# A change to a kernel

A Trainium2 kernel in raw Bass. Each change is traced through the code before it is run; then its result is given, and at the end why.

## The inputs

From the reference program:

~~~python
kernel_name = 'mk_conv_preact_d2_conv_nchw256_r2_3f93f1'
~~~

The reference program's inputs, by name, type and shape:

~~~text
x: float32 [2, 128, 32, 32]
L0_conv_Wq: float32 [8, 16, 16]
L0_conv_bq: float32 [8, 16]
L0_conv_Wk: float32 [8, 16, 16]
L0_conv_bk: float32 [8, 16]
L0_conv_Wv: float32 [8, 16, 16]
L0_conv_bv: float32 [8, 16]
L0_conv_Wp: float32 [8, 16, 16]
L0_conv_bp: float32 [8, 16]
L1_conv_conv_w: float32 [128, 1, 7, 7]
L1_conv_conv_b: float32 [128]
L1_conv_ln_g: float32 [128]
L1_conv_ln_b: float32 [128]
L1_conv_w1: float32 [128, 512]
L1_conv_b1: float32 [512]
L1_conv_w2: float32 [512, 128]
L1_conv_b2: float32 [128]
~~~

## The kernel

This version passes the check below. Parts that the changes do not touch are left out, as marked.

~~~python
from contextlib import ExitStack
import concourse.bass as bass
from concourse import mybir
F32 = mybir.dt.float32
BF16 = mybir.dt.bfloat16
F32R = mybir.dt.float32r
ACT = mybir.ActivationFunctionType
ALU = mybir.AluOpType
AX = mybir.AxisListType
P = 128
B = 2
HEADS, D = 8, 16
SIDE = 32
N = SIDE * SIDE
T = B * HEADS
NT = N // P
HALF = N // 2
PARTS = 2
TERMS = 3
# ... lines 20 to 26 stand in the diff
VW = 32
PR = 4
KS = 7
PAD = KS // 2
WIDE = SIDE + 2 * PAD
PADDED = WIDE * WIDE
SHIFTS = 4
CG = P // SHIFTS
# ... lines 35 to 40 left out
DVE_TAPS = (14, 12)
# ... lines 42 to 44 left out
POOL_TAPS = tuple(KS * KS - PE_TAPS[b] - DVE_TAPS[b] for b in range(B))
PIECES = ((0, 0, N), (1, 0, HALF), (1, HALF, N))
OUTPUTS = PIECES[:-1] + ((1, HALF, HALF + N // 4), (1, HALF + N // 4, N))
TOP = SIDE // 2 + PAD
GN_EPS = 1e-5
# ... lines 50 to 52 left out
C_SOON = V_B1 + FC
(C_WV, C_WP, C_ID, C_CENTRE, C_MEAN, C_ONES, C_MASK) = range(C_SOON, C_SOON + 7 * P, P)
C_TAPS = C_MASK + CG
C_CONV = C_TAPS + TAPS
C_END = C_CONV + KS * KS
# ... lines 58 to 84 stand in the diff
        def sem(name):
            return ctx.enter_context(nc.semaphore(name))
        xs = sb("xs", [P, B, N])
        xn = sb("xn", [P, B, N])
        w = sb("w", [P, C_END])
        bv = sb("bv", [P, 1])
        bout = sb("bout", [P, 1])
        hl = sb("hl", [P, B, 2, PARTS, N], F32R)
        qs = sb("qs", [P, CELLS * N], F32R)
        ks = sb("ks", [P, CELLS * N], F32R)
        minus = sb("minus", [PARTS, N])
        yc2 = sb("yc2", [P, B, N])
        diag = sb("diag", [P, N])
        va = sb("va", [P, T * NT * VW])
        pr = sb("pr", [P, PR, N])
        mx = sb("mx", [P, 2, NT])
        mparts = sb("mparts", [P, 2, PARTS * NT], F32R)
        mrows = sb("mrows", [PARTS * NT, 2, P], F32R)
        u = sb("u", [P, 2, 2 * P])
        rden = sb("rden", [P, 2, 4, 2])
        ot = sb("ot", [P, NT, T * D])
        oc = sb("oc", [P, B, N])
        x1 = xs
# ... lines 108 to 110 left out
        gn_tiles = [[sb(f"gn{k}_{n}", [P, m]) for n, m in (("stats", 12), ("chan", 2), ("dev", 1), ("spread", 1),
                                                           ("vareps", 1), ("rstd", 1), ("mean", 1))]
                    for k in range(2 * B)]
        variance = sb("variance", [P, len(PIECES), N // 4])
# ... lines 115 to 118 left out
        loaded = sb("loaded", [P, 1])
        warm = sb("warm", [P, HALF], BF16)
        b1s = sb("b1s", [P, FC])
        w1s = sb("w1s", [P, HID])
        w1g = sb("w1g", [P, HID])
# ... lines 124 to 134 stand in the diff
        acc_pool = spare[:, 2 * N:3 * N]
        product = spare[:, 3 * N:4 * N]
        products = [product, acc[1]]
        y = [xn[:, b, :] for b in range(B)]
        yc = [yc2[:, b, :] for b in range(B)]
        sq = y
        yn = yc2
        hid = [halves[0].rearrange("p (f n) -> p f n", f=FC), pr]
        fin = [oc[:, b, :] for b in range(B)]
        lower = ps[:, 4:6, :].rearrange("p a n -> p (a n)")
        upper = ps[:, 6:8, :].rearrange("p a n -> p (a n)")
        projected = [sm, [lower, upper]]
        conv_out = sm[0]
        centred = sm[1]
        mlp_out = lower
        def var_out(k):
            return sm[0][:, 0:quarter(k)] if k == 0 else pv[:, P * k:P * k + quarter(k)]
        def scale_out(k):
            return sm[1] if k == 0 else mi
        def quarter(k):
            return (PIECES[k][2] - PIECES[k][1]) // 4
        def tiles(k):
# ... lines 157 to 162 stand in the diff
        ones = w[:, C_ONES:C_ONES + P]
        def vec(c, n=1):
            return w[:, c:c + n]
        def image(tile):
            return tile.rearrange("p (a c) -> p a c", c=SIDE)
        def window(k, tap):
            _, lo, hi = PIECES[k]
# ... lines 170 to 175 left out
        def S(name, b=None):
            full = name if b is None else f"{name}_{b}"
            if full not in made:
                made[full] = sem(full)
            return made[full]
        s_ready = sem("s_ready")
        max_done = sem("max_done")
        m_step = sem("m_step")
        mt_ready = sem("mt_ready")
        mt_done = sem("mt_done")
        s_mrow = [sem(f"s_mrow{r}") for r in range(2)]
        st_ready = sem("st_ready")
        exp_done = sem("exp_done")
        pv_done = sem("pv_done")
        u_ready = sem("u_ready")
        ot_ready = sem("ot_ready")
# ... lines 192 to 199 stand in the diff
                v.wait_ge(*arrived(c))
                nc.vector.bn_stats(stats[:, 6 * c:6 * c + 6],
                                   source[:, c * HALF:(c + 1) * HALF]).then_inc(S("gn_stats"), 1)
            v.wait_ge(S("gn_stats"), 2 * n + 2)
            nc.vector.bn_aggr(chan[:, :], stats[:, :]).then_inc(S("gn_chan"), 1)
        def gn_spread(v, n):
# ... lines 206 to 212 stand in the diff
            nc.vector.scalar_tensor_tensor(out=spread[:, :], in0=dev[:, :], scalar=dev[:, 0:1], in1=chan[:, 1:2],
# ... lines 214 to 220 stand in the diff
            v.wait_ge(S("gn_rstd"), n + 1)
            if len(dest.shape) == 2:
                nc.vector.tensor_scalar(dest, source, mean[:, 0:1], rs[:, 0:1],
                                        ALU.subtract, ALU.mult).then_inc(done, 1)
            else:
                for c in range(2):
                    rows = slice(c * SIDE // 2, (c + 1) * SIDE // 2)
                    nc.vector.tensor_scalar(dest[:, rows, :], image(source)[:, rows, :], mean[:, 0:1], rs[:, 0:1],
# ... lines 229 to 239 stand in the diff
            g.wait_ge(S("gn_ve"), n + 1)
            nc.gpsimd.tensor_tensor(rs[:, :], ve[:, :], power[:, 0:1], ALU.pow).then_inc(S("gn_rstd"), 1)
        def stack(queue, i, t, n):
            order, dst = ((Q_ORDER, qs), (K_ORDER, ks))[i]
            queue.wait_ge(S(f"part{i}{n}", t // HEADS), 1)
            h = t % HEADS
            for g in range(TERMS):
                if order[g] == n:
                    queue.dma_start(
                        dst[rows_of(t) + g * D:rows_of(t) + (g + 1) * D, cell_of(t):cell_of(t) + N].bitcast(F32),
                        hl[h * D:(h + 1) * D, t // HEADS, i, n, :].bitcast(F32)).then_inc(S("stack", t), 16)
        @block.sync
        def _(sp):
            for c in range(2):
                cols = slice(c * HALF, (c + 1) * HALF)
                sp.dma_start(xs[:, 0, cols], x[0][:, cols]).then_inc(S(f"x_half{c}"), 16)
            sp.dma_start(w[:, 0:C_SOON], wpack[:, 0:C_SOON]).then_inc(S("w_soon"), 16)
            sp.dma_start(xs[:, 1, :], x[1]).then_inc(S("x_1"), 16)
            sp.dma_start(w[:, C_SOON:C_END], wpack[:, C_SOON:C_END]).then_inc(S("w"), 16)
            sp.dma_start(bv[:, :], bvrow.rearrange("a p -> p a")).then_inc(S("bv"), 16)
            for t in range(2):
                for n in range(PARTS):
                    stack(sp, 0, t, n)
            sp.wait_ge(S("minus"), 1)
            for r in range(2):
                sp.dma_start(
                    ks[r * GROUP_ROWS + STACK:r * GROUP_ROWS + ROWS, :].bitcast(F32).rearrange("p (a n) -> p a n", n=N),
                    minus[:, :].rearrange("p (a n) -> p a n", a=1).broadcast_to([PARTS, CELLS, N]))\
                    .then_inc(S("kones"), 16)
            for t in range(2, 4):
                for n in range(PARTS):
                    stack(sp, 0, t, n)
                    stack(sp, 1, t, n)
            sp.dma_start(w1s[:, :], w1).then_inc(S("w12"), 16)
            sp.dma_start(w2s[:, :, :], w2.rearrange("(f p) c -> p f c", p=P)).then_inc(S("w12"), 16)
            def row_max(s):
                sp.wait_ge(mt_done, s + 1)
                sp.dma_start(qs[rows_of(s) + STACK:rows_of(s) + ROWS, cell_of(s):cell_of(s) + N].bitcast(F32)
# ... lines 278 to 284 stand in the diff
            def replicate(b):
                ends = (0, TOP * WIDE, (SIDE + PE_ROWS[b] - 1) * WIDE)
                for h in range(2):
                    lo, hi = ends[h], ends[h + 1]
                    sp.wait_ge(S("xpad", b), h + 1)
                    sp.dma_start(pad_dram[b, :, lo + h * (SHIFTS - 1):hi + SHIFTS - 1],
                                 xpad[:, lo + h * (SHIFTS - 1):hi + SHIFTS - 1]).then_inc(S(f"pad_sent{h}", b), 16)
                for h in range(2):
                    lo, hi = ends[h], ends[h + 1]
                    sp.wait_ge(S(f"pad_sent{h}", b), 16)
                    if b:
                        sp.wait_ge(S("conv0", b - 1), 1)
                        sp.wait_ge(S("conv1", b - 1), 1)
                    for s in range(SHIFTS):
                        sp.dma_start(xr[s * CG:(s + 1) * CG, :, lo:hi],
# ... lines 300 to 302 left out
            for t in range(1, T):
                row_max(t)
                if t + 3 < T:
                    next_stack(t + 3)
                if t == FINISH + 3:
                    replicate(0)
            replicate(1)
            for k, (b, lo, hi) in enumerate(OUTPUTS):
                sp.wait_ge(S("fin"), k + 1)
                sp.dma_start(out[b][:, lo:hi], fin[b][:, lo:hi]).then_inc(S("out"), 16)
            sp.wait_ge(S("out"), 16 * len(OUTPUTS))
        @block.gpsimd
        def _(g):
# ... lines 316 to 320 left out
            nc.gpsimd.memset(va[:, :].rearrange("p (t v) -> p t v", v=VW)[:, :, D:D + 1], 1.0).then_inc(S("va0"), 1)
# ... lines 322 to 326 left out
            def split_max(s):
                r = s % 2
                if s >= 2:
                    g.wait_ge(mt_ready, s - 1)
                g.wait_ge(max_done, NT * s + NT)
                high, low = (mparts[:, r, n * NT:(n + 1) * NT] for n in range(PARTS))
                nc.gpsimd.tensor_copy(high, mx[:, r, :]).then_inc(m_step, 1)
                g.wait_ge(m_step, 2 * s + 1)
                nc.gpsimd.tensor_tensor(low, mx[:, r, :], high, ALU.subtract).then_inc(m_step, 1)
# ... lines 336 to 350 left out
            nc.gpsimd.tensor_scalar(w1g[:, :], w1s[:, :], vec(V_G), 0.0, ALU.mult, ALU.add).then_inc(S("w1g"), 1)
            def conv_taps(lo, hi):
                for k in range(lo, min(hi, POOL_TAPS[0])):
# ... lines 354 to 364 left out
                    else:
# ... lines 366 to 369 left out
                        nc.gpsimd.tensor_tensor(acc_pool, acc_pool, product, ALU.add).then_inc(S("pool_tap", 0), 1)
# ... lines 371 to 387 left out
            g.wait_ge(S("stack", T - 1), 16 * 2 * TERMS)
# ... lines 389 to 401 left out
        def _(a):
            a.wait_ge(S("power"), 2)
            nc.scalar.activation(loaded[:, :], zeros[:, 0:1], ACT.Exp).then_inc(S("loaded"), 1)
            a.wait_ge(S("w_soon"), 16)
            a.wait_ge(S("va0"), 2)
            def values(b):
                a.wait_ge(S("projv", b), 1)
                for c in range(2):
                    for j in range(4):
                        last = nc.scalar.activation(
                            va[:, :].rearrange("p (t j v) -> p j t v", j=NT, v=VW)
                            [:, 4 * c + j, b * HEADS:(b + 1) * HEADS, 0:D],
                            st[c][:, j * P:(j + 1) * P].rearrange("p (h d) -> p h d", d=D), ACT.Copy)
                last.then_inc(S("va", b), 1)
            for i in range(2):
                a.wait_ge(S(f"proj{i}", 0), 1)
                nc.scalar.activation(hl[:, 0, i, 0, :], sm[i], ACT.Identity, bias=vec(V_BQ + i))\
                    .then_inc(S(f"part{i}0", 0), 1)
            for t in range(2):
                for n in range(PARTS):
                    stack(nc.scalar, 1, t, n)
            values(0)
            for i in range(2):
                a.wait_ge(S(f"proj{i}", 1), 1)
                nc.scalar.activation(hl[:, 1, i, 0, :], projected[1][i], ACT.Identity, bias=vec(V_BQ + i))\
                    .then_inc(S(f"part{i}0", 1), 1)
                nc.scalar.activation(hl[:, 1, i, 1, :].bitcast(F32), projected[1][i], ACT.Identity, bias=vec(V_BQ + i))\
                    .then_inc(S(f"copied{i}"), 1)
            values(1)
            def copy_max(s):
# ... lines 432 to 438 stand in the diff
                    a.wait_ge(ot_ready, t - 1)
                nc.scalar.activation(u[:, t % 2, :], pv[:, 0:2 * P], ACT.Copy).then_inc(u_ready, 1)
            def head(t, also={}):
                for j in range(NT):
                    n = NT * t + j
                    for c in range(2):
# ... lines 445 to 464 stand in the diff
                nc.scalar.activation(sq[b][:, lo:hi], centred[:, lo:hi], ACT.Square).then_inc(S("sq"), 1)
                nc.scalar.activation(yc[b][:, lo:hi], centred[:, lo:hi], ACT.Copy).then_inc(S("yc"), 1)
            def gelus(k, first=0, end=FC):
                b, lo, hi = PIECES[k]
                for f in range(first, end):
                    a.wait_ge(S("hid"), FC * k + f + 1)
                    a.wait_ge(S("b1"), 1)
                    nc.scalar.activation(hid[b][:, f, lo:hi], sm[f % 2][:, lo:hi], ACT.Gelu,
                                         bias=b1s[:, f:f + 1]).then_inc(S("gelu"), 1)
            def first_products(lo, hi):
                for m in range(lo, min(hi, POOL_TAPS[0] - ALONE)):
# ... lines 476 to 478 left out
                    nc.scalar.activation(image(products[m % 2]), window(0, tap), ACT.Copy, scale=weight(tap))\
                        .then_inc(S("act_product", 0), 1)
            def half_products(h, lo, hi):
                for k in range(lo, min(hi, POOL_TAPS[1])):
# ... lines 483 to 485 left out
                    if k == 0:
                        dest = acc_pool[:, h * HALF:(h + 1) * HALF]
                    else:
                        m = (POOL_TAPS[1] - 1) * h + k - 1
                        if m >= 2:
                            a.wait_ge(S("pool_tap", 1), m - 1)
                        dest = product[:, m % 2 * HALF:(m % 2 + 1) * HALF]
                    nc.scalar.activation(image(dest), window(1 + h, tap), ACT.Copy, scale=weight(tap))\
                        .then_inc(S("act_product", 1), 1)
            head(T - 2, {j: lambda m=j - 1: first_products(m, m + 1) for j in range(1, NT)})
            head(T - 1, {3: lambda: ln_square(0)})
            copy_u(T - 1)
            a.wait_ge(S("ot_T", 1), 1)
            nc.scalar.activation(oc[:, 1, 0:HALF], lower[:, 0:HALF], ACT.Copy).then_inc(S("oc", 1), 1)
            gelus(0)
            half_products(0, 0, POOL_TAPS[1])
            half_products(1, 0, 5)
            ln_square(1)
            half_products(1, 5, POOL_TAPS[1])
            gelus(1, 0, 2)
            ln_square(2)
# ... lines 507 to 509 left out
        def _(v):
            def low_part(i):
                v.wait_ge(S(f"proj{i}", 0), 1)
                v.wait_ge(S(f"part{i}0", 0), 1)
                nc.vector.scalar_tensor_tensor(out=hl[:, 0, i, 1, :], in0=sm[i], scalar=vec(V_BQ + i),
                                               in1=hl[:, 0, i, 0, :].bitcast(F32), op0=ALU.add, op1=ALU.subtract)\
                    .then_inc(S(f"part{i}1", 0), 1)
            gn_stats(v, 0, xs[:, 0, :], lambda c: (S(f"x_half{c}"), 16))
            gn_spread(v, 0)
            gn_vareps(v, 0)
            gn_apply(v, 0, xs[:, 0, :], xn[:, 0, :], S("xn", 0))
            gn_stats(v, 1, xs[:, 1, :], lambda c: (S("x_1"), 16))
            gn_spread(v, 1)
            v.wait_ge(S("w_soon"), 16)
            low_part(0)
            gn_vareps(v, 1)
            low_part(1)
            gn_apply(v, 1, xs[:, 1, :], xn[:, 1, :], S("xn", 1))
            v.wait_ge(S("value_bias"), 1)
            nc.vector.tensor_tensor(bout[:, :], mi[:, 2 * B:2 * B + 1], vec(V_BP), ALU.add).then_inc(S("bout"), 1)
            def maxima(s, i):
# ... lines 531 to 557 stand in the diff
                b, first, end = PIECES[k]
                before = DVE_TAPS[b] * (k - b)
                sums = image(acc[b][:, first:end])
                for n in range(lo, DVE_TAPS[b] if hi is None else min(hi, DVE_TAPS[b])):
                    tap = PE_TAPS[b] + n
                    if n == 0:
                        v.wait_ge(S("xpad", b), 2)
                        if b == 0:
                            v.wait_ge(S("stack", T - 1), 16 * 2 * TERMS)
                        nc.vector.tensor_scalar(sums, window(k, tap), weight(tap), vec(V_CB), ALU.mult, ALU.add)\
                            .then_inc(S("dve_tap", b), 1)
                    else:
                        v.wait_ge(S("dve_tap", b), before + n)
                        nc.vector.scalar_tensor_tensor(out=sums, in0=window(k, tap), scalar=weight(tap), in1=sums,
                                                       op0=ALU.mult, op1=ALU.add).then_inc(S("dve_tap", b), 1)
            def conv_sum(k):
# ... lines 574 to 576 left out
                nc.vector.tensor_tensor(acc[b][:, lo:hi], acc[b][:, lo:hi], acc_pool[:, lo:hi], ALU.add)\
                    .then_inc(S("acc"), 1)
                v.wait_ge(S("acc"), k + 1)
                v.wait_ge(S(f"conv{lo // HALF}", b), 1)
                v.wait_ge(S(f"conv{hi // HALF - 1}", b), 1)
                nc.vector.tensor_tensor(y[b][:, lo:hi], conv_out[:, lo:hi], acc[b][:, lo:hi], ALU.add)\
                    .then_inc(S("y"), 1)
            def ln_copy(k):
                v.wait_ge(S("ln_var"), k + 1)
                nc.vector.tensor_copy(variance[:, k, 0:quarter(k)], var_out(k)).then_inc(S("ln_row"), 1)
            def ln_eps(k):
                v.wait_ge(S("ln_turned"), k + 1)
                nc.vector.tensor_scalar(vareps[:, k, 0:tiles(k)], var_turned(k), LN_EPS, None, ALU.add)\
                    .then_inc(S("ln_ve"), 1)
            def ln_diag(k):
# ... lines 592 to 594 left out
                nc.vector.tensor_tensor(
                    diag[:, 0:tiles(k) * P].rearrange("p (i c) -> p i c", c=P),
                    ident.rearrange("p (a c) -> p a c", a=1).broadcast_to([P, tiles(k), P]),
                    rstd[:, k, 0:tiles(k)].rearrange("p (i a) -> p i a", a=1).broadcast_to([P, tiles(k), P]), ALU.mult)\
# ... lines 599 to 603 left out
                nc.vector.tensor_tensor(yn[:, b, lo:hi], yc[b][:, lo:hi], scale_out(k)[:, 0:hi - lo], ALU.mult)\
                    .then_inc(S("yn"), 1)
            def output(k):
                for b, lo, hi in OUTPUTS[k:] if k == len(PIECES) - 1 else OUTPUTS[k:k + 1]:
# ... lines 608 to 626 stand in the diff
            conv_taps(0, 3, 5)
            normalise(T - 3)
            conv_taps(0, 5)
            conv_sum(0)
            normalise(T - 2)
# ... lines 632 to 635 left out
            normalise(T - 1)
            v.wait_ge(S("ot_T", 1), 2)
            nc.vector.tensor_copy(oc[:, 1, HALF:N], lower[:, HALF:N]).then_inc(S("oc_low"), 1)
            for c in range(2):
                v.wait_ge(S("projp", 1), c + 1)
                cols = slice(c * HALF, (c + 1) * HALF)
                nc.vector.scalar_tensor_tensor(out=x1[:, 1, cols], in0=lower[:, cols], scalar=bout[:, 0:1],
                                               in1=xs[:, 1, cols], op0=ALU.add, op1=ALU.add).then_inc(S("x1", 1), 1)
            gn_stats(v, B + 1, x1[:, 1, :], lambda c: (S("x1", 1), c + 1))
            gn_spread(v, B + 1)
            gn_vareps(v, B + 1)
# ... lines 647 to 649 left out
            gn_apply(v, B + 1, x1[:, 1, :], inner, S("xpad", 1))
# ... lines 651 to 670 left out
        def _(t_):
            def project(b, i, lo=0, hi=2):
                t_.wait_ge(S("xn", b), 1)
                if b:
                    t_.wait_ge(S("va", 0), 1)
                    t_.wait_ge(S("gn_ve"), B)
                    t_.wait_ge(S("bout"), 1)
                for c in range(lo, hi):
                    last = nc.tensor.matmul(projected[b][i][:, c * HALF:(c + 1) * HALF], vec(C_WQ + i * P, P),
                                            xn[:, b, c * HALF:(c + 1) * HALF], start=True, stop=True)
                if hi == 2:
                    last.then_inc(S(f"proj{i}", b), 1)
            def project_v(b, lo, hi):
# ... lines 684 to 686 left out
                for j in range(lo, hi):
                    o = st[j // 4][:, (j % 4) * P:(j % 4 + 1) * P]
                    last = nc.tensor.matmul(o, xn[:, b, j * P:(j + 1) * P], vec(C_WV, P), start=True, stop=True)
                if hi == NT:
                    last.then_inc(S("projv", b), 1)
            def value_bias():
                t_.wait_ge(S("bv"), 16)
                t_.wait_ge(S("w"), 16)
                t_.wait_ge(S("gn_ve"), B)
                nc.tensor.matmul(mi[:, 2 * B:2 * B + 1], vec(C_WP, P), bv[:, :], start=True, stop=True)\
                    .then_inc(S("value_bias"), 1)
            def keep_busy(n):
                for _ in range(n):
# ... lines 700 to 703 left out
            gn_pe_mean(t_, 0)
            keep_busy(2)
            gn_pe_var(t_, 0)
            keep_busy(5)
            project(0, 0)
            gn_pe_mean(t_, 1)
# ... lines 710 to 727 stand in the diff
                if c == 1:
# ... lines 729 to 760 stand in the diff
                t, j = divmod(n, NT)
                if j == 0 and t:
                    t_.wait_ge(u_ready, t)
                t_.wait_ge(exp_done, 2 * n + 2)
                for q in range(4):
                    last = nc.tensor.matmul(pv[q * VW:(q + 1) * VW, 0:2 * P], va[:, n * VW:(n + 1) * VW],
# ... lines 767 to 818 stand in the diff
                    project_v(0, 4 * i - 4, 4 * i)
                if s == 0 and i in (3, 4, 5, 6):
# ... lines 821 to 837 stand in the diff
                for m in range(lo, hi):
                    dy, e = m // SPAN, m % SPAN
                    at = (dy + half * SIDE // 2) * WIDE + e * SHIFTS
                    for g in range(GROUPS):
                        rows = xr[:, g, at:at + SIDE // 2 * WIDE].rearrange("p (a c) -> p a c", c=WIDE)
                        last = nc.tensor.matmul(conv_out[g * CG:(g + 1) * CG, half * HALF:(half + 1) * HALF],
                                                wt[:, g * KS * SPAN + m, :], rows[:, :, 0:SIDE],
                                                start=(m == 0), stop=(m == PE_RUNS[b] - 1))
                if hi == PE_RUNS[b]:
                    last.then_inc(S(f"conv{half}", b), 1)
            def first_bias():
                t_.wait_ge(S("w12"), 32)
                t_.wait_ge(S("wt"), 1)
                t_.wait_ge(max_done, NT * T)
                for f in range(FC):
                    last = nc.tensor.matmul(sm[1][:, f:f + 1], w1s[:, f * P:(f + 1) * P], vec(V_B), start=True, stop=True)
                last.then_inc(S("lnb"), 1)
            def banks(k):
                _, lo, hi = PIECES[k]
                return [slice(c, c + HALF) for c in range(lo, hi, HALF)]
            def centre_out(k):
# ... lines 859 to 861 left out
                for cols in banks(k):
                    last = nc.tensor.matmul(centred[:, cols], centre, y[b][:, cols], start=True, stop=True)
                last.then_inc(S("centred"), 1)
            def ln_var(k):
                b, lo, _ = PIECES[k]
# ... lines 867 to 869 left out
                for q in range(4):
                    last = nc.tensor.matmul(var_out(k)[q * VW:(q + 1) * VW, :], w[:, C_MEAN:C_MEAN + VW],
                                            sq[b][:, lo + q * quarter(k):lo + (q + 1) * quarter(k)],
                                            start=True, stop=True)
                last.then_inc(S("ln_var"), 1)
            def ln_turn(k):
                t_.wait_ge(S("ln_row"), k + 1)
                for n in range(quarter(k) // P):
                    last = nc.tensor.matmul(var_turned(k).rearrange("p (q n) -> p q n", n=quarter(k) // P)[:, :, n],
                                            variance[:, k, n * P:(n + 1) * P], ident[:, 0:P:VW],
                                            start=True, stop=True)
                last.then_inc(S("ln_turned"), 1)
            def ln_scale(k):
                t_.wait_ge(S("diag"), k + 1)
                t_.wait_ge(*((S("yn"), 2) if k == 2 else (S("yc"), k + 1)))
                for c in range(len(banks(k))):
                    last = nc.tensor.matmul(scale_out(k)[:, c * HALF:(c + 1) * HALF], ones,
                                            diag[:, c * HALF:(c + 1) * HALF], start=True, stop=True)
                last.then_inc(S("scale"), 1)
            def mlp(k, f, c=None):
# ... lines 890 to 893 left out
                elif f >= 2:
                    t_.wait_ge(S("gelu"), FC * k + f - 1)
                for n, cols in enumerate(banks(k)):
                    if c is None or c == n:
                        last = nc.tensor.matmul(sm[f % 2][:, cols], w1g[:, f * P:(f + 1) * P],
                                                yn[:, b, cols], start=True, stop=True)
                if c != 0:
                    last.then_inc(S("hid"), 1)
            def mlp_down(k, f):
                b = PIECES[k][0]
                t_.wait_ge(S("gelu"), FC * k + f + 1)
                if f == 0:
                    if k:
                        t_.wait_ge(S("fin"), 1)
                    else:
                        t_.wait_ge(S("x1", 1), 2)
                for cols in banks(k):
                    last = nc.tensor.matmul(mlp_out[:, cols], w2s[:, f, :], hid[b][:, f, cols],
# ... lines 912 to 924 stand in the diff
                last = nc.tensor.transpose(lower[:, i * P:(i + 1) * P], ot[:, i, P:2 * P], ident)
                if i % (NT // 2) == NT // 2 - 1:
                    last.then_inc(S("ot_T", 1), 1)
            for c, done in enumerate((S("oc", 1), S("oc_low"))):
                t_.wait_ge(done, 1)
                nc.tensor.matmul(lower[:, c * HALF:(c + 1) * HALF], vec(C_WP, P), oc[:, 1, c * HALF:(c + 1) * HALF],
# ... lines 931 to 934 left out
            gn_pe_mean(t_, B + 1)
            mlp(0, 2, 1)
            gn_pe_var(t_, B + 1)
# ... lines 938 to 944 left out
            centre_out(1)
            conv(1, 1, 1, 3)
            ln_var(1)
# ... lines 948 to 972 left out
def kernel(**inputs):
# ... lines 974 to 976 left out
    def get(name):
        return np.ascontiguousarray(inputs[name])
# ... lines 979 to 1016 left out
~~~

## The check

Each version is built for the chip and then run in the instruction-level simulator with its race detector on. The run must end, and the outputs must be finite and agree with the reference within bounds. A version can fail by a data race, a semaphore race, a deadlock, NaN or inf, wrong values, a read of memory that it has not written, or a refusal by the build. The simulator fills memory that was never written with NaN and refuses most reads of bytes that still belong to an earlier tile.

## Change 1, to the kernel above

~~~diff
--- before.py
+++ after.py
@@ -20,7 +20,7 @@
 STACK = TERMS * D
 ROWS = STACK + PARTS
 GROUP_ROWS = 64
-CELLS = 2
+CELLS = 3
 Q_ORDER = (0, 0, 1)
 K_ORDER = (0, 1, 0)
 SCALE = float(D) ** -0.5
@@ -58,27 +58,36 @@
 FINISH = HEADS + 1
 OT_AT = 128
 LAG = 1
-GAP = 3
-def maxima_plan():
-    tiles = [(s, i) for s in range(T) for i in range(NT)]
+THIRD = T - 2
+OC_AT, PROJ_AT, MEAN_AT, VAR_AT = 1, 5, 5, 7
+def uses_of_sm():
+    tiles = [("max", s, i) for s in range(T) for i in range(NT)]
     first = [tiles.pop(0) for _ in range(2 * NT - LAG)]
-    counts = [[1] * NT for _ in range(T)]
-    for j in range(LAG, LAG + GAP):
-        counts[FINISH][j] = 0
-    for t in range(FINISH + 1, FINISH + 3):
-        counts[t][NT - 1] = 2
-    return first, [[[tiles.pop(0) for _ in range(n) if tiles] for n in head] for head in counts]
-def max_turn(t):
-    return 3 if t <= FINISH else 6 if t == FINISH + 1 else 5
-def u_turn(t):
-    return 5 if t <= FINISH else 3
+    first.insert(NT + 2, ("turn", -1))
+    plan = []
+    for t in range(T):
+        for j in range(NT):
+            step = [tiles.pop(0)] if tiles else []
+            if j == LAG + 2 and t < THIRD:
+                step.append(("turn", t))
+            if t == FINISH:
+                step += [("oc",)] * (j == OC_AT) + [("proj",)] * (j == PROJ_AT)
+            if t == FINISH + 1:
+                step += [("mean",)] * (j == MEAN_AT) + [("var",)] * (j == VAR_AT)
+            plan.append(step)
+    return first, plan
 def rows_of(t):
     return t // 2 % 2 * GROUP_ROWS
 def cell_of(t):
-    return t % 2 * N
+    return (t // 4 * 2 + t % 2) % CELLS * N
+def last_in_cell(t):
+    return max(s for s in range(t) if rows_of(s) == rows_of(t) and cell_of(s) == cell_of(t))
 def build(nc, x, wpack, bvrow, ones3, w1, w2, out):
     pad_dram = nc.dram_tensor("pad_dram", (B, P, PADDED + SHIFTS), F32, kind="Internal").ap()
-    first_tiles, plan = maxima_plan()
+    first_uses, plan = uses_of_sm()
+    order = first_uses + [use for step in plan for use in step]
+    half_of = {use: n % 2 for n, use in enumerate(order)}
+    previous = {use: order[n - 2] for n, use in enumerate(order) if n >= 2}
     with ExitStack() as ctx:
         def sb(name, shape, dt=F32):
             return ctx.enter_context(nc.sbuf_tensor(name, shape, dt))
@@ -124,11 +133,18 @@
         w2s = sb("w2s", [P, FC, P])
         ps = ctx.enter_context(nc.psum_tensor("ps", [P, 8, HALF], F32))
         sm = [ps[:, 2 * i:2 * i + 2, :].rearrange("p a n -> p (a n)") for i in range(2)]
-        st = [ps[:, 4 + i, :] for i in range(2)]
+        st = [ps[:, b, :] for b in (4, 5, 7)]
         pv = ps[:, 6, :]
         mi = ps[:, 7, :]
-        mt = mi[0:PARTS * NT, 0:P]
-        otp = mi[:, OT_AT:OT_AT + 2 * P].rearrange("p (k q v) -> p q k v", q=4, v=VW)
+        def mt_of(s):
+            where = sm[half_of["turn", s - 1]] if s <= THIRD else mi
+            return where[0:PARTS * NT, 0:P]
+        def ut_of(t):
+            if t + 1 < THIRD:
+                return sm[half_of["turn", t + 1]][:, HALF:HALF + 2 * P]
+            return mi[:, OT_AT:OT_AT + 2 * P]
+        def otp_of(t):
+            return ut_of(t).rearrange("p (k q v) -> p q k v", q=4, v=VW)
         halves = [hl[:, b, :, :, :].rearrange("p i r n -> p (i r n)").bitcast(F32) for b in range(B)]
         spare = halves[1]
         acc = [spare[:, b * N:(b + 1) * N] for b in range(B)]
@@ -157,6 +173,8 @@
             return (PIECES[k][2] - PIECES[k][1]) // P
         def var_turned(k):
             return sm[0][:, HALF:HALF + NT] if k == 0 else pv[:, 3 * P + NT * k:3 * P + NT * k + tiles(k)]
+        def st_of(h):
+            return st[h % 3] if h < 2 * NT * THIRD else st[h % 2]
         ident = w[:, C_ID:C_ID + P]
         centre = w[:, C_CENTRE:C_CENTRE + P]
         group = w[:, C_GROUP:C_GROUP + P]
@@ -192,8 +210,10 @@
         rd_ready = sem("rd_ready")
         ot_done = sem("ot_done")
         block = ctx.enter_context(nc.Block())
-        def later(t, n):
-            return not isinstance(t, int) or t >= n
+        def gn_out(n, k):
+            if n == B:
+                return sm[half_of[("mean", "var")[k],]][:, 0:1]
+            return mi[:, 2 * n + k:2 * n + k + 1]
         def gn_stats(v, n, source, arrived):
             stats, chan, _, _, _, _, _ = gn_tiles[n]
             for c in range(2):
@@ -206,7 +226,7 @@
             _, chan, dev, spread, _, _, mean = gn_tiles[n]
             v.wait_ge(S("gn_mean"), n + 1)
             v.wait_ge(S("gn_chan"), n + 1)
-            nc.vector.tensor_copy(mean[:, :], mi[:, 2 * n:2 * n + 1]).then_inc(S("gn_mean2"), 1)
+            nc.vector.tensor_copy(mean[:, :], gn_out(n, 0)).then_inc(S("gn_mean2"), 1)
             v.wait_ge(S("gn_mean2"), n + 1)
             nc.vector.tensor_tensor(dev[:, :], chan[:, 0:1], mean[:, :], ALU.subtract).then_inc(S("gn_dev"), 1)
             v.wait_ge(S("gn_dev"), n + 1)
@@ -214,7 +234,7 @@
                                            op0=ALU.mult, op1=ALU.add).then_inc(S("gn_spread"), 1)
         def gn_vareps(v, n):
             v.wait_ge(S("gn_var"), n + 1)
-            nc.vector.tensor_scalar(gn_tiles[n][4][:, :], mi[:, 2 * n + 1:2 * n + 2], GN_EPS, None, ALU.add)\
+            nc.vector.tensor_scalar(gn_tiles[n][4][:, :], gn_out(n, 1), GN_EPS, None, ALU.add)\
                 .then_inc(S("gn_ve"), 1)
         def gn_apply(v, n, source, dest, done):
             rs, mean = gn_tiles[n][5:7]
@@ -229,11 +249,11 @@
                                             ALU.subtract, ALU.mult).then_inc(done, 1)
         def gn_pe_mean(t, n):
             t.wait_ge(S("gn_chan"), n + 1)
-            nc.tensor.matmul(mi[:, 2 * n:2 * n + 1], group, gn_tiles[n][1][:, 0:1], start=True, stop=True)\
+            nc.tensor.matmul(gn_out(n, 0), group, gn_tiles[n][1][:, 0:1], start=True, stop=True)\
                 .then_inc(S("gn_mean"), 1)
         def gn_pe_var(t, n):
             t.wait_ge(S("gn_spread"), n + 1)
-            nc.tensor.matmul(mi[:, 2 * n + 1:2 * n + 2], group, gn_tiles[n][3][:, :], start=True, stop=True)\
+            nc.tensor.matmul(gn_out(n, 1), group, gn_tiles[n][3][:, :], start=True, stop=True)\
                 .then_inc(S("gn_var"), 1)
         def gn_pool(g, n):
             ve, rs = gn_tiles[n][4:6]
@@ -278,7 +298,8 @@
                              .rearrange("r (i p) -> r i p", p=P),
                              mrows[:, s % 2, :].bitcast(F32)).then_inc(s_mrow[s % 2], 16)
             def next_stack(t):
-                sp.wait_ge(st_ready, 2 * NT * (t - 3))
+                if t not in (2, 3, 4, 6):
+                    sp.wait_ge(st_ready, 2 * NT * (last_in_cell(t) + 1))
                 for n in range(PARTS):
                     stack(sp, 0, t, n)
                     stack(sp, 1, t, n)
@@ -432,7 +453,7 @@
                 a.wait_ge(mt_ready, s + 1)
                 if s >= 2:
                     a.wait_ge(s_mrow[s % 2], 16 * (s // 2))
-                nc.scalar.activation(mrows[:, s % 2, :], mt, ACT.Copy).then_inc(mt_done, 1)
+                nc.scalar.activation(mrows[:, s % 2, :], mt_of(s), ACT.Copy).then_inc(mt_done, 1)
             def copy_u(t):
                 a.wait_ge(pv_done, NT * t + NT)
                 if t >= 2:
@@ -445,20 +466,20 @@
                         a.wait_ge(st_ready, 2 * n + c + 1)
                         if c == 0 and n >= PR:
                             a.wait_ge(pv_done, n - PR + 1)
-                        nc.scalar.activation(pr[:, n % PR, c * HALF:(c + 1) * HALF], st[c], ACT.Exp,
+                        nc.scalar.activation(pr[:, n % PR, c * HALF:(c + 1) * HALF], st_of(2 * n + c), ACT.Exp,
                                              scale=SCALE).then_inc(exp_done, 1)
                     if j == 0 and t:
                         copy_u(t - 1)
-                    if j == max_turn(t) and t + 1 < T:
+                    if j == LAG + 3 and t + 1 < T:
                         copy_max(t + 1)
                     if j in also:
                         also[j]()
             def copy_oc():
                 a.wait_ge(S("ot_T", 0), 1)
-                nc.scalar.activation(oc[:, 0, :], sm[0], ACT.Copy).then_inc(S("oc", 0), 1)
+                nc.scalar.activation(oc[:, 0, :], sm[half_of["oc",]], ACT.Copy).then_inc(S("oc", 0), 1)
             copy_max(0)
             for t in range(T - 2):
-                head(t, {LAG + 1: copy_oc} if t == FINISH else {})
+                head(t, {OC_AT + 1: copy_oc} if t == FINISH else {})
             def ln_square(k):
                 b, lo, hi = PIECES[k]
                 a.wait_ge(S("centred"), k + 1)
@@ -531,27 +552,36 @@
                 v.wait_ge(s_ready, NT * s + (i + 1))
                 if i == 0 and s >= 2:
                     v.wait_ge(m_step, 2 * s - 2)
-                nc.vector.tensor_reduce(mx[:, s % 2, i:i + 1], sm[i % 2], AX.X, ALU.max).then_inc(max_done, 1)
+                nc.vector.tensor_reduce(mx[:, s % 2, i:i + 1], sm[half_of["max", s, i]], AX.X, ALU.max).then_inc(max_done, 1)
             def normalise(t):
                 r = t % 2
                 v.wait_ge(ot_ready, t + 1)
-                nc.vector.reciprocal(rden[:, r, :, :], otp[:, :, :, D]).then_inc(rd_ready, 1)
+                nc.vector.reciprocal(rden[:, r, :, :], otp_of(t)[:, :, :, D]).then_inc(rd_ready, 1)
                 v.wait_ge(rd_ready, t + 1)
                 nc.vector.tensor_tensor(
                     ot[:, :, t * D:(t + 1) * D].rearrange("p (q k) d -> p q k d", k=2),
-                    otp[:, :, :, 0:D],
+                    otp_of(t)[:, :, :, 0:D],
                     rden[:, r, :, :].rearrange("p q (k a) -> p q k a", a=1).broadcast_to([P, 4, 2, D]), ALU.mult).then_inc(ot_done, 1)
+            def use(kind, *of):
+                if kind == "max":
+                    maxima(*of)
+                elif kind == "turn" and of[0] >= 1:
+                    normalise(of[0] - 1)
+                elif kind == "proj":
+                    residual()
+                elif kind == "mean":
+                    gn_spread(v, B)
+                elif kind == "var":
+                    gn_vareps(v, B)
             def head(t, also={}):
                 for j in range(NT):
-                    for s, i in plan[t][j]:
-                        maxima(s, i)
-                    if j == u_turn(t) + 1 and t:
-                        normalise(t - 1)
+                    for given in plan[NT * t + j]:
+                        use(*given)
                     if j in also:
                         also[j]()
             def residual():
                 v.wait_ge(S("projp", 0), 1)
-                nc.vector.scalar_tensor_tensor(out=x1[:, 0, :], in0=sm[1], scalar=bout[:, 0:1], in1=xs[:, 0, :],
+                nc.vector.scalar_tensor_tensor(out=x1[:, 0, :], in0=sm[half_of["proj",]], scalar=bout[:, 0:1], in1=xs[:, 0, :],
                                                op0=ALU.add, op1=ALU.add).then_inc(S("x1", 0), 1)
             inner = xpad[:, 0:PADDED].rearrange("p (a c) -> p a c", c=WIDE)[:, PAD:PAD + SIDE, PAD:PAD + SIDE]
             def conv_taps(k, lo, hi=None):
@@ -608,19 +638,18 @@
                     v.wait_ge(S("mlp"), k + 1)
                     nc.vector.scalar_tensor_tensor(out=fin[b][:, lo:hi], in0=mlp_out[:, lo:hi], scalar=vec(V_B2),
                                                    in1=x1[:, b, lo:hi], op0=ALU.add, op1=ALU.add).then_inc(S("fin"), 1)
-            for s, i in first_tiles:
-                maxima(s, i)
+            for given in first_uses:
+                use(*given)
             def apply_mid():
                 v.wait_ge(S("xpad0"), 1)
                 gn_apply(v, B, x1[:, 0, :], inner, S("xpad", 0))
-            also = {FINISH: {LAG + GAP: residual},
-                    FINISH + 1: {4: lambda: gn_stats(v, B, x1[:, 0, :], lambda c: (S("x1", 0), 1))},
-                    FINISH + 2: {0: lambda: gn_spread(v, B), 2: lambda: gn_vareps(v, B), 4: apply_mid}}
+            also = {FINISH + 1: {1: lambda: gn_stats(v, B, x1[:, 0, :], lambda c: (S("x1", 0), 1))},
+                    FINISH + 2: {2: apply_mid}}
             for t in range(T - 2):
                 head(t, also.get(t, {}))
-            for tiles_of in plan[T - 2]:
-                for s, i in tiles_of:
-                    maxima(s, i)
+            for step in plan[NT * THIRD:]:
+                for given in step:
+                    use(*given)
             conv_taps(0, 0, 3)
             v.wait_ge(S("lnb"), 1)
             nc.vector.tensor_tensor(b1s[:, :], sm[1][:, 0:FC], vec(V_B1, FC), ALU.add).then_inc(S("b1"), 1)
@@ -710,18 +739,31 @@
             project(0, 1)
             gn_pe_var(t_, 1)
             keep_busy(9)
+            def free(given):
+                if given not in previous:
+                    return
+                kind, *of = previous[given]
+                if kind == "max":
+                    t_.wait_ge(max_done, NT * of[0] + of[1] + 1)
+                elif kind == "turn":
+                    t_.wait_ge(mt_done, of[0] + 2)
+                    if of[0] >= 1:
+                        t_.wait_ge(ot_done, of[0])
+                elif kind == "oc":
+                    t_.wait_ge(S("oc", 0), 1)
+                elif kind == "proj":
+                    t_.wait_ge(S("x1", 0), 1)
+                elif kind == "mean":
+                    t_.wait_ge(S("gn_mean2"), B + 1)
+                elif kind == "var":
+                    t_.wait_ge(S("gn_ve"), B + 1)
             def scores(s, i, c):
                 if c == 0:
-                    if NT * s + i >= 2:
-                        t_.wait_ge(max_done, NT * s + (i - 1))
+                    free(("max", s, i))
                     if i == 0:
                         t_.wait_ge(S("stack", s), 16 * 2 * TERMS)
-                    if (s, i) == (FINISH + 2, 0):
-                        t_.wait_ge(S("oc", 0), 1)
-                    if (s, i) == (FINISH + 2, 1):
-                        t_.wait_ge(S("x1", 0), 1)
                 rows = slice(rows_of(s), rows_of(s) + STACK)
-                last = nc.tensor.matmul(sm[i % 2][:, c * HALF:(c + 1) * HALF],
+                last = nc.tensor.matmul(sm[half_of["max", s, i]][:, c * HALF:(c + 1) * HALF],
                                         qs[rows, cell_of(s) + i * P:cell_of(s) + (i + 1) * P],
                                         ks[rows, cell_of(s) + c * HALF:cell_of(s) + (c + 1) * HALF],
                                         start=True, stop=True)
@@ -729,32 +771,24 @@
                     last.then_inc(s_ready, 1)
             def turn_max(s):
                 t_.wait_ge(m_step, 2 * s + 2)
-                if s >= 1:
-                    t_.wait_ge(mt_done, s)
-                before = s - 1 if u_turn(s - 1) < max_turn(s - 1) else s - 2
-                if before >= 1:
-                    t_.wait_ge(ot_done, before)
-                nc.tensor.transpose(mt, mparts[:, s % 2, :].bitcast(F32), ident).then_inc(mt_ready, 1)
+                nc.tensor.transpose(mt_of(s), mparts[:, s % 2, :].bitcast(F32), ident).then_inc(mt_ready, 1)
             def turn_u(t):
                 t_.wait_ge(u_ready, t + 1)
-                before = t + 3 if max_turn(t + 1) < u_turn(t + 1) else t + 2
-                t_.wait_ge(mt_done, min(before, T))
-                if t == FINISH + 1:
-                    t_.wait_ge(S("gn_ve"), B + 1)
-                if t >= 1:
-                    t_.wait_ge(ot_done, t)
                 for i in range(2):
-                    last = nc.tensor.transpose(mi[:, OT_AT + i * P:OT_AT + (i + 1) * P],
+                    last = nc.tensor.transpose(ut_of(t)[:, i * P:(i + 1) * P],
                                                u[:, t % 2, i * P:(i + 1) * P], ident)
                 last.then_inc(ot_ready, 1)
-            def scores_t(n, c):
+            def scores_t(h):
+                n, c = h // 2, h % 2
                 t, j = divmod(n, NT)
-                if n:
-                    t_.wait_ge(exp_done, 2 * n + c - 1)
+                if h >= 2 * NT * THIRD:
+                    t_.wait_ge(exp_done, h - 1)
+                elif h >= 3:
+                    t_.wait_ge(exp_done, h - 2)
                 if j == 0 and c == 0:
                     t_.wait_ge(s_mrow[t % 2], 16 * (t // 2 + 1))
                 rows = slice(rows_of(t), rows_of(t) + ROWS)
-                nc.tensor.matmul(st[c], ks[rows, cell_of(t) + j * P:cell_of(t) + (j + 1) * P],
+                nc.tensor.matmul(st_of(h), ks[rows, cell_of(t) + j * P:cell_of(t) + (j + 1) * P],
                                  qs[rows, cell_of(t) + c * HALF:cell_of(t) + (c + 1) * HALF],
                                  start=True, stop=True).then_inc(st_ready, 1)
             def times_v(n):
@@ -767,52 +801,59 @@
                                             pr[:, n % PR, 2 * P * q:2 * P * (q + 1)],
                                             start=(j == 0), stop=(j == NT - 1))
                 last.then_inc(pv_done, 1)
+            def other(kind, *of):
+                free((kind, *of))
+                if kind == "turn":
+                    turn_max(of[0] + 1)
+                    if of[0] >= 1:
+                        turn_u(of[0] - 1)
+                elif kind == "oc":
+                    finish_turn()
+                elif kind == "proj":
+                    finish_project()
+                elif kind == "mean":
+                    gn_pe_mean(t_, B)
+                elif kind == "var":
+                    gn_pe_var(t_, B)
             def head(t, also=()):
-                for j in range(NT):
-                    n = NT * t + j
-                    here = plan[t][j]
-                    if n + 1 < NT * T:
-                        scores_t(n + 1, 0)
-                    if here:
-                        scores(*here[0], 0)
-                    if n + 1 < NT * T:
-                        scores_t(n + 1, 1)
-                    if here:
-                        scores(*here[0], 1)
-                    if n:
-                        times_v(n - 1)
-                    if j == max_turn(t) and t + 1 < T:
-                        turn_max(t + 1)
-                    if j == u_turn(t) and t:
-                        turn_u(t - 1)
-                    for at, function, *given in also:
-                        if at == j:
-                            function(*given)
-                    for s, i in here[1:]:
-                        scores(s, i, 0)
-                        scores(s, i, 1)
+                for m in range(NT * t, NT * (t + 1), 2):
+                    given = plan[m] + plan[m + 1]
+                    halves = [(*use[1:], c) for use in given if use[0] == "max" for c in range(2)]
+                    for k in range(4):
+                        if 2 * m + 3 + k < 2 * NT * T:
+                            scores_t(2 * m + 3 + k)
+                        if k < len(halves):
+                            scores(*halves[k])
+                    for use in given:
+                        if use[0] != "max":
+                            other(*use)
+                    for j in (m, m + 1):
+                        times_v(j)
+                    for j in (m, m + 1):
+                        for at, function, *arguments in also:
+                            if NT * t + at == j:
+                                function(*arguments)
             def finish_turn():
                 t_.wait_ge(ot_done, HEADS)
-                t_.wait_ge(max_done, NT * (FINISH + 2) - 1)
                 for i in range(NT):
-                    last = nc.tensor.transpose(sm[0][:, i * P:(i + 1) * P], ot[:, i, 0:P], ident)
+                    last = nc.tensor.transpose(sm[half_of["oc",]][:, i * P:(i + 1) * P], ot[:, i, 0:P], ident)
                 last.then_inc(S("ot_T", 0), 1)
             def finish_project():
                 t_.wait_ge(S("oc", 0), 1)
-                t_.wait_ge(max_done, NT * (FINISH + 2))
                 for c in range(2):
-                    last = nc.tensor.matmul(sm[1][:, c * HALF:(c + 1) * HALF], vec(C_WP, P),
+                    last = nc.tensor.matmul(sm[half_of["proj",]][:, c * HALF:(c + 1) * HALF], vec(C_WP, P),
                                             oc[:, 0, c * HALF:(c + 1) * HALF], start=True, stop=True)
                 last.then_inc(S("projp", 0), 1)
-            def mid_mean():
-                t_.wait_ge(mt_done, FINISH + 3)
-                t_.wait_ge(ot_done, FINISH + 1)
-                gn_pe_mean(t_, B)
             for i in range(2):
                 t_.wait_ge(S(f"part{i}1", 0), 1)
             value_bias()
             keep_busy(10)
-            for s, i in first_tiles:
+            for kind, *of in first_uses:
+                if kind == "turn":
+                    t_.wait_ge(S("copied1"), 1)
+                    other(kind, *of)
+                    continue
+                s, i = of
                 for c in range(2):
                     scores(s, i, c)
                 if s == 0 and i in (1, 2):
@@ -821,17 +862,12 @@
                     project(1, (i - 3) // 2, (i - 3) % 2, (i - 3) % 2 + 1)
                 if (s, i) in ((0, 7), (1, 0), (1, 1)):
                     project_v(1, 3 * (i + 1) % 8 if s else 0, min(3 * (i + 2), 8) if s else 3)
-                if (s, i) == (1, 2):
-                    t_.wait_ge(S("copied1"), 1)
-                    turn_max(0)
             t_.wait_ge(S("kones"), 32)
             t_.wait_ge(S("va", 1), 1)
-            for c in range(2):
-                scores_t(0, c)
-            also = {FINISH: [(LAG, finish_turn), (LAG + 2, finish_project)],
-                    FINISH + 2: [(0, mid_mean), (2, gn_pe_var, t_, B)]}
-            for t in range(T - 2):
-                head(t, also.get(t, ()))
+            for h in range(3):
+                scores_t(h)
+            for t in range(THIRD):
+                head(t)
             def conv(b, half, lo, hi):
                 if lo == 0:
                     t_.wait_ge(S(f"rep{half}", b), 16 * SHIFTS)
@@ -912,13 +948,19 @@
                                             start=(f == 0), stop=(f == FC - 1), skip_group_check=True)
                 if f == FC - 1:
                     last.then_inc(S("mlp"), 1)
+            def turn_last_max():
+                t_.wait_ge(exp_done, 2 * NT * THIRD)
+                turn_max(T - 1)
+            def turn_u_of(t):
+                t_.wait_ge(mt_done, T)
+                t_.wait_ge(ot_done, t)
+                turn_u(t)
             units = PE_RUNS[0]
-            head(T - 2, also=[(1, first_bias)]
+            head(T - 2, also=[(1, first_bias), (LAG + 2, turn_last_max), (LAG + 4, turn_u_of, T - 3)]
                  + [(1 + n * 7 // (2 * units), conv, 0, n // units, n % units, n % units + 1) for n in range(2 * units)])
             head(T - 1,
-                 also=[(2, centre_out, 0), (4, ln_var, 0), (4, ln_turn, 0), (7, ln_scale, 0)])
-            times_v(NT * T - 1)
-            turn_u(T - 1)
+                 also=[(LAG + 2, turn_u_of, T - 2), (2, centre_out, 0), (4, ln_var, 0), (4, ln_turn, 0), (7, ln_scale, 0)])
+            turn_u_of(T - 1)
             mlp(0, 0, 0)
             t_.wait_ge(ot_done, T)
             for i in range(NT):
~~~

### Trace

1. Hunks in order.
- `CELLS` 2→3: `qs`, `ks` grow 4 KiB each per partition.
- `maxima_plan` becomes `uses_of_sm`; `cell_of` rotates three cells; `last_in_cell`, `half_of`, `previous` are new.
- `st` becomes banks 4, 5, 7; `mt_of`, `ut_of`, `otp_of` move into `sm` halves for early heads; `st_of(h)` is new.
- `gn_out`: group norm number `B` moves to `sm`, in spread, vareps, mean and var.
- `next_stack`: new `st_ready` wait.
- Scalar queue: `mt_of`, `st_of`, `copy_max` at j = 4, `copy_oc` at j = 2.
- Vector queue: `use` runs the plan; `residual`, `gn_stats`, `apply_mid` move.
- PE queue: `free`, `other`, `scores_t(h)`, a `head` that handles two steps per trip, `turn_last_max`, `turn_u_of`.

2. Cells. Rows block 0 holds heads 0,1,4,5,8,9,12,13 in cells 0,1,2,0,1,2,0,1; block 64 does the same for heads 2,3,6,7,10,11,14,15. `last_in_cell` gives 5→0, 7→2, 8→1, 9→4, 10→3, 11→6, 12→5, 13→8, 14→7, 15→10; heads 4 and 6 have an unused cell and are excluded from the `max` of an empty sequence. Can the sync queue hold up a head that it waits for? `next_stack(15)` follows `row_max(12)` and waits 176 (head 10 finished); `row_max(12)` belongs to head 11. `next_stack(9)` waits 80 (head 4) after `row_max(6)`, and `row_max(7)` is needed only at head 7. No cycle, and `sp.wait_ge(st_ready, 2 * NT * (last_in_cell(t) + 1))` covers the overwritten rows. `row_max(s)` comes after `next_stack(s)`, so its rows are covered too.

3. Order of `sm` uses. The first list has 15 maxima, with turn -1 after tile (1,1). Turn -1 is index 10, half 0; its previous use is (1,0). Tile (1,3), index 12, then waits `mt_done` 1. The scalar queue reaches `copy_max(0)` after `values(1)`, whose `projv` comes at (1,1), before the turn. This closes.

4. Steady state, head t. Turn t sits at step 8t+3; `turn_max(t + 1)` needs 8t+16 maxima and the vector queue has 8t+19 by then. The previous use is the max of step 8t+2. The max of step 8t+5 follows on the same half and waits `mt_done` t+2 and `ot_done` t. `mt` lies in the first bank of the half and `ut` in the second, so the scalar read and the PE write use different banks. Does the PE, which issues both maxima of a pair before the others, break `previous`? All other uses sit at odd j (1, 3, 5, 7), so list order and issue order agree.

5. Heads 9 and 10. `oc` at step 73 has previous max 72; max 75 waits `S("oc", 0)`; `copy_oc` runs at scalar j = 2. `proj` at 77 has previous max 76; max 79 waits `x1`. `mean` at 85 and `var` at 87 are released by `gn_mean2` 3 and `gn_ve` 3, waited by max 87 and max 89. Maxima completed before `apply_mid` number 106, the same as before. The unprinted gpsimd lines therefore see no fewer maxima at that point.

6. End of `sm` turns. 113 tiles occupy steps 0 to 112; turn 13 at step 107 is released by max 109. `first_bias` waits `max_done` 128 before `conv` writes `sm[0]`. `normalise` of heads 0 to 12 comes from turns 1 to 13, and of 13 to 15 from the tail calls. Bank 7 passes from `st` to `mi` after `exp_done` 224 in `turn_last_max`, and each `turn_u_of` waits `mt_done` 16 and `ot_done` t. These close.

7. `scores_t` with three banks. h < 224 waits `exp_done` h-2, which means exponential h-3 is complete, the previous user of `st[h % 3]`. At 224 the bank is `st[0]`, last used by 222, and the wait is 223. At 225 the wait is 224, covering user 223 of `st[1]`. The memory is safe. For h ≥ 224 the wait demands exponential h-2.

8. Run-ahead of the new PE `head`. Trip m issues `scores_t(2m+3)` to `scores_t(2m+6)`, then `times_v(m)`, `times_v(m+1)`, and only then the `also` entries of both steps. In the two-bank region, `scores_t(2m+6)` waits `exp_done` 2m+5, so exponential 2m+4, in scalar step m+2, must be complete. Question: does the scalar queue wait, before step m+2, for something the PE issues in the same trip's `also`?

9. Middle trip, m = 114 (head 14, j = 2, 3): `scores_t(234)` needs exponential 232, the first half of j = 4. `copy_max(15)` comes after both halves of j = 4, so the scalar queue gets there without `turn_last_max`. Trip m = 120: `scores_t(246)` needs exponential 244, j = 2 of head 15. `copy_u(14)` before it needs `pv_done` 120, supplied in trip 118, and `ot_ready` 13, supplied by turn 13. Both trips close.

10. Trip m = 122 (head 15, j = 2, 3): h = 247, 248, 249, 250, all below 256. `t_.wait_ge(exp_done, h - 1)` for h = 250 asks for 249, so exponential 248 must finish. That is n = 124, j = 4, c = 0.
The scalar queue runs `head(T - 1, {3: lambda: ln_square(0)})`: after exponentials 246 and 247 at j = 3, `also[j]()` calls `ln_square(0)`, which begins with `a.wait_ge(S("centred"), k + 1)`, value 1.
`centred` is raised only in `centre_out`. `centre_out(0)` is registered at 2, so the PE issues it in trip 122 after `scores_t(250)` and both `times_v`.
The PE therefore waits for exponential 248, which stands behind `ln_square(0)`, which waits for `centre_out(0)`, which stands behind `scores_t(250)`. That is a closed cycle. `exp_done` stops at 248 and `centred` at 0.

11. Could something else raise either semaphore? `exp_done` rises once per exponential, in queue order, and 248 are all that precede `ln_square(0)`. `centre_out(1)` comes later on the PE queue. In the old `head`, step j = 2 issued only the two halves of step j = 3 (h = 246, 247) before `centre_out(0)`, so the scalar queue never had to pass j = 3 first. The unprinted lines of `centre_out` could only add waits.

12. SBUF growth is 8 KiB per partition. The total cannot be formed, because `xr`, `wt` and `xpad` are declared in unprinted lines. A rough sum of the visible tensors leaves room.

13. Weighing: cells, halves, banks and releases close in steps 2 to 7. The fault of step 10 holds on every schedule, since both sides are in-order queues with counts fixed by the code. No earlier race or wrong value was found in the printed lines. The forecast is a deadlock in head 15, at `scores_t(250)` against `ln_square(0)`.

Verdict before the run: it deadlocks (chance of passing: 4 in 100).

### Result

The version deadlocked.

~~~text
DeadlockException: Deadlock detected!
simulate(): machine quiescent with 49 timeline(s) still parked — deadlock:
  core 0 I-1275: parked on SemWait { wait: SyncWait { sync_type: semaphore, id: 189, ant_name: Some("centred"), wait_mode: sem_ge_imm, wait_value: Some(1), wait_reg: None }, receive_overhead_ns: 8 }
  core 0 I-1843: parked on SemWait { wait: SyncWait { sync_type: semaphore, id: 111, ant_name: Some("ot_ready"), wait_mode: sem_ge_imm, wait_value: Some(15), wait_reg: None }, receive_overhead_ns: 7 }
  core 0 I-270: parked on SemWait { wait: SyncWait { sync_type: semaphore, id: 152, ant_name: Some("xpad_1"), wait_mode: sem_ge_imm, wait_value: Some(1), wait_reg: None }, receive_overhead_ns: 0 }
  core 0 I-3803: parked on SemWait { wait: SyncWait { sync_type: semaphore, id: 108, ant_name: Some("exp_done"), wait_mode: sem_ge_imm, wait_value: Some(249), wait_reg: None }, receive_overhead_ns: 29 }
[cut]
~~~

## Trying a fix

Step 10 found this fault. I-3803 waits `exp_done` 249, which is `scores_t(250)`; I-1275 waits `centred` 1, which is `ln_square(0)`. Exponential 248 must precede `ln_square(0)`. Moving its call from 3 to 4 supplies that and keeps the PE's pairing; the printed message is cut.

~~~diff
--- before.py
+++ after.py
@@ -515,5 +515,5 @@
                         .then_inc(S("act_product", 1), 1)
             head(T - 2, {j: lambda m=j - 1: first_products(m, m + 1) for j in range(1, NT)})
-            head(T - 1, {3: lambda: ln_square(0)})
+            head(T - 1, {4: lambda: ln_square(0)})
             copy_u(T - 1)
             a.wait_ge(S("ot_T", 1), 1)
~~~

At j = 4 exponentials 248 and 249 precede `ln_square(0)`, so `scores_t(250)` passes and `centre_out(0)` follows. The next trip needs exponential 252, after `ln_square(0)`, whose `centred` is then already raised. `pr` needs `pv_done` 122 and 123, both from issued products. The order of squares and copies stays. The risk is a second fault hidden in the tail, where bank 7 and the left-out waits of `ln_var` and `ln_diag` meet; it looks small. Chance of passing: 86 in 100.

The patched version passed the check.

The pass confirms the cure: `scores_t(250)` no longer stands behind `ln_square(0)`. It proves no hunk alone, and the patched version was not run on a chip. The patch gives up the place of `ln_square(0)` ahead of exponentials 248 and 249; the PE's pairing stays. "Exponential 248 must precede `ln_square(0)`" holds only for that PE order: registering `centre_out(0)` at 1, in trip 120, would also put it ahead of `scores_t(250)`. That was not run, and it rests on the waits of `centre_out`, which are left out.

## Why change 1 failed

The rule comes from the code: in-order queues and fixed counts form a cycle. Before the change, the PE's step j = 2 issued only h = 246 and 247 ahead of `centre_out(0)`, which kept these lines safe. A chip would be harmed too (not run): the Trainium skill's hang page names an unsatisfiable set of semaphore waits as a cause of hangs, and its TensorE page keeps matmuls in program order.

The trace in hindsight. The forecast was right. Step 10 decided it, with step 8 posing the question and step 7 giving the count. Step 9 closes head 14 although the waits inside `first_products` are partly left out; the message shows that the PE got past that head in this run. Step 12's "leaves room" was a guess; the version was built and ran, which settles the space.

To carry over. When a queue's loop is regrouped so that one trip issues several steps' producers before the side work of those steps, recompute the highest semaphore count that trip waits for, and check that no other engine needs the trip's side work before it can supply that count.
